# Extra indirect row gathers of varied row count and width on the GPSIMD queue, after the head gathers

A Trainium2 kernel in raw Bass, reviewed for correctness before it was run.

## The reference

~~~python
import numpy as np
import jax
import jax.numpy as jnp
def _softmax(x, axis=-1):
    return jax.nn.softmax(x, axis=axis)
def _gelu(x):
    return jax.nn.gelu(x, approximate=True)
def _silu(x):
    return jax.nn.silu(x)
def _sigmoid(x):
    return jax.nn.sigmoid(x)
def _layernorm(x, axis=-1, eps=1e-05):
    m = jnp.mean(x, axis=axis, keepdims=True)
    v = jnp.var(x, axis=axis, keepdims=True)
    return (x - m) / jnp.sqrt(v + eps)
def _scatter_add(tgt, idx, src, axis=0):
    return tgt.at[idx].add(src)
def _segment_sum(src, seg, n):
    return jax.ops.segment_sum(src, seg, n)
kernel_name = 'mk_gnn_preln_d1_gnn_r8_a41c92'
def setup_inputs(seed: int=0):
    np.random.seed(seed)
    _w = jnp.asarray
    def _rec_inputs():
        import jax
        import jax.numpy as jnp
        _gk = jax.random.key(seed)
        x = -0.0005121 + 1.001 * jax.random.normal(jax.random.fold_in(_gk, 1), (12500, 64), jnp.float32)
        src = jax.random.randint(jax.random.fold_in(_gk, 2), (200000,), 0, 12500, jnp.int32)
        dst = jnp.minimum((12500 * jax.random.uniform(jax.random.fold_in(_gk, 3), (200000,)) ** 2.0).astype(jnp.int32), 99999)
        _o = jnp.argsort(dst, stable=True)
        src = src[_o]
        dst = dst[_o]
        edge_type_64 = jax.random.randint(jax.random.fold_in(_gk, 12), (200000,), 0, 64, jnp.int32)
        edge_weight1 = jax.random.uniform(jax.random.fold_in(_gk, 13), (200000, 1), jnp.float32, 0.0, 0.999998)
        return (x, src, dst, edge_type_64, edge_weight1)
    x, src, dst, edge_type_64, edge_weight1 = _rec_inputs()
    def _L0_gnn_setup():
        import jax, jax.numpy as jnp
        import numpy as np
        N_NODES = 6250
        N_EDGES = 200000
        IN_F = 64
        OUT_F = 64
        NUM_RELS = 64
        NUM_BASES = 64
        BN_EPS = 1e-05
        key = jax.random.key(seed)
        ks = jax.random.split(key, 12)
        node_feats = jax.random.normal(ks[0], (N_NODES, IN_F), dtype=jnp.float32)
        src = jax.random.randint(ks[1], (N_EDGES,), 0, N_NODES, dtype=jnp.int32)
        dst = jax.random.randint(ks[2], (N_EDGES,), 0, N_NODES, dtype=jnp.int32)
        etype = jax.random.randint(ks[3], (N_EDGES,), 0, NUM_RELS, dtype=jnp.int32)
        norm = jax.random.uniform(ks[4], (N_EDGES, 1), dtype=jnp.float32)
        basis = jax.random.normal(ks[5], (NUM_BASES, IN_F, OUT_F), dtype=jnp.float32) * (1.0 / np.sqrt(IN_F))
        comp = jax.random.normal(ks[6], (NUM_RELS, NUM_BASES), dtype=jnp.float32) * (1.0 / np.sqrt(NUM_BASES))
        bias = jnp.zeros((OUT_F,), dtype=jnp.float32)
        res_w = jax.random.normal(ks[7], (OUT_F, IN_F), dtype=jnp.float32) * (1.0 / np.sqrt(IN_F))
        res_b = jnp.zeros((OUT_F,), dtype=jnp.float32)
        gamma = jnp.ones((OUT_F,), dtype=jnp.float32)
        beta = jnp.zeros((OUT_F,), dtype=jnp.float32)
        return {'node_feats': node_feats, 'src': src, 'dst': dst, 'etype': etype, 'norm': norm, 'basis': basis, 'comp': comp, 'bias': bias, 'res_w': res_w, 'res_b': res_b, 'gamma': gamma, 'beta': beta}
    _L0_gnn_all = _L0_gnn_setup()
    _L0_gnn_in = {k: v for k, v in _L0_gnn_all.items() if k in ('basis', 'comp', 'bias', 'res_w', 'res_b', 'gamma', 'beta')}
    del _L0_gnn_all
    return {'x': x, 'src': src, 'dst': dst, 'edge_type_64': edge_type_64, 'edge_weight1': edge_weight1, 'L0_gnn_basis': _L0_gnn_in['basis'], 'L0_gnn_comp': _L0_gnn_in['comp'], 'L0_gnn_bias': _L0_gnn_in['bias'], 'L0_gnn_res_w': _L0_gnn_in['res_w'], 'L0_gnn_res_b': _L0_gnn_in['res_b'], 'L0_gnn_gamma': _L0_gnn_in['gamma'], 'L0_gnn_beta': _L0_gnn_in['beta']}
def reference(x, src, dst, edge_type_64, edge_weight1, L0_gnn_basis, L0_gnn_comp, L0_gnn_bias, L0_gnn_res_w, L0_gnn_res_b, L0_gnn_gamma, L0_gnn_beta):
    import jax
    import jax.numpy as jnp
    def _L0_gnn_ref(node_feats, src, dst, etype, norm, basis, comp, bias, res_w, res_b, gamma, beta):
        import jax, jax.numpy as jnp
        import numpy as np
        N_NODES = 6250
        N_EDGES = 200000
        IN_F = 64
        OUT_F = 64
        NUM_RELS = 64
        NUM_BASES = 64
        BN_EPS = 1e-05
        N = node_feats.shape[0]
        R = comp.shape[0]
        W = jnp.einsum('rb,bio->rio', comp, basis)
        msg = node_feats[src] * norm
        seg = etype.astype(jnp.int32) * N + dst
        s = jax.ops.segment_sum(msg, seg, num_segments=R * N)
        s = s.reshape(R, N, -1)
        h = jnp.einsum('rni,rio->no', s, W) + bias
        h = jax.nn.relu(h)
        res = jax.nn.relu(node_feats @ res_w.T + res_b)
        y = h + res
        mean = jnp.mean(y, axis=0)
        var = jnp.var(y, axis=0)
        return (y - mean) * jax.lax.rsqrt(var + BN_EPS) * gamma + beta
    h = jnp.maximum(_layernorm(x, axis=-1), 0.0)
    x = x + _L0_gnn_ref(h, src, dst, edge_type_64, edge_weight1, L0_gnn_basis, L0_gnn_comp, L0_gnn_bias, L0_gnn_res_w, L0_gnn_res_b, L0_gnn_gamma, L0_gnn_beta)
    return x
_drawn_inputs = setup_inputs
def setup_inputs(seed=0):
    import zlib
    import numpy as np
    out = dict(_drawn_inputs(seed))
    spreads = {'L0_gnn_bias': (0.0, 0.278),
     'L0_gnn_res_b': (0.0, 0.1),
     'L0_gnn_gamma': (1.0, 0.2),
     'L0_gnn_beta': (0.0, 0.1)}
    factors = {}
    for name, (base, spread) in spreads.items():
        noise = np.random.default_rng([zlib.crc32(name.encode()), seed]).standard_normal(out[name].shape)
        drawn = base * np.exp(spread * noise) if base else spread * noise
        out[name] = jnp.asarray(drawn.astype(out[name].dtype))
    for name, factor in factors.items():
        out[name] = (out[name] * factor).astype(out[name].dtype)
    return out
~~~

## The kernel before

This version passed the check below.

Parts that the change does not touch are left out, as marked.

~~~python
import math
from contextlib import ExitStack
import concourse.bass as bass
from concourse import mybir
F32 = mybir.dt.float32
I32 = mybir.dt.int32
BF16 = mybir.dt.bfloat16
ALU = mybir.AluOpType
ACT = mybir.ActivationFunctionType
AX = mybir.AxisListType.X
P = 128
BANK = 512
LN_EPS = 1e-5
BN_EPS = 1e-5
GT = 8
GE = GT * P
CLS = 8
NZB = 4
ZT = 4
NZS = 4
NY = 26
NOH = 14
LNT = 14
HEAD = 504
HC = 4
HB = 8
NRING = 8
HEAD_ENDS = (204, 290, 355, 410, 459, HEAD)
HEAD_NODES = (5, 6, 7, 8, 8, 9)
SUM_NODES = 256
HALF = 32
NABS = 8
NHOH = 4
REL_STEP = 4
WIN_BLOCK = 19
WINS = (72, 84, 96, 112, 128, 144, 160)
WIN = max(WINS)
DONE_GROUP, DONE_NODES, DONE_STEP = 176, 9216, 5
def rgcn_kernel(nc, x, src, dst, etype, weight, basis, comp, bias, res_w, res_b, gamma, beta, out):
    N, F = x.shape
    E = src.shape[0]
    R = comp.shape[0]
    NT = math.ceil(N / P)
    LAST = N - (NT - 1) * P
    NQ = NT // 2
    NCH = math.ceil(NT * P / BANK)
    NCLS = R // CLS
    NG = math.ceil(E / GE)
    LE = E - (NG - 1) * GE
    NTILES = math.ceil(E / P)
    HG = HEAD // GT
    NGZ = NG - HG
    GA, GB = math.ceil(NGZ / 2), NGZ // 2
    EH = HEAD * P
    HR = HEAD // HC
    NHB = HEAD // HB
    NHK = len(HEAD_ENDS)
    NZT = NTILES - HEAD
    NLN = NT // LNT
    assert NLN + 2 == F // CLS + 1 and NT % 2 == 0 and NT % LNT == 0 and CLS * F == BANK and F == 64 and R == 2 * HALF
    assert 64 < GB <= GA <= P and HEAD % GT == 0 and HEAD % HB == 0 and HR <= P and len(WINS) * WIN_BLOCK == NGZ
    units = [(g, range(GT)) for g in range(NGZ - 1)] + [(NGZ - 1, range(NZT - (NGZ - 1) * GT))]
    seq = [(HEAD + g * GT + i, u, k, len(tiles)) for u, (g, tiles) in enumerate(units) for k, i in enumerate(tiles)]
    assert len(seq) == NZT
    unit_end = [n for n, (_, _, k, size) in enumerate(seq) if k == size - 1]
    def window(u):
        return WINS[u // WIN_BLOCK]
    chunk_of = [sum(t >= end for end in HEAD_ENDS) for t in range(HEAD)]
    chunk_from = (0,) + HEAD_ENDS[:-1]
    METAS = ["key", "lo", "hi", ("idx", 0), ("rel", 0), ("wgt", 0), ("idx", 1), ("rel", 1), ("wgt", 1), "hstats", "zstats"]
    METAS_AT = 4
    HKEYS_AT, ZROWS_AT = 2, 3
    EPI = 2 * BANK
    NEPI = math.ceil(NT * P / EPI)
    EPI_EARLY = DONE_NODES // EPI
# ... lines 76 to 79 left out
    DUMP = NT * P
    ROWS = DUMP + P
# ... lines 82 to 90 left out
    HEAD_FROM, HEAD_UNTIL = 4, unit_end[done_unit] - 2 * NOH
    sums, done = [], 0
    for t in range(NZT):
        sums.append(("tile", t))
        until = len(head_items) * (t + 1 - HEAD_FROM) // (HEAD_UNTIL - HEAD_FROM)
        while done < min(until, len(head_items)):
            sums.append(head_items[done])
            done += 1
    assert done == len(head_items)
    table = nc.dram_tensor("z_table", [NCLS * N * CLS, F], F32)
    accd = nc.dram_tensor("acc_rows", [ROWS, F], F32)
    hd = nc.dram_tensor("head_rows", [NHB, P, HB * F], F32)
    wd = nc.dram_tensor("w_full", [P, HALF * F], F32)
    with ExitStack() as ctx:
        def sb(name, shape, dt=F32):
            return ctx.enter_context(nc.sbuf_tensor(name, shape, dt))
        def sem(name):
            return ctx.enter_context(nc.semaphore(name))
        ARENA = NT * P + SUM_NODES + 16
        NCLEAR, NSC = math.ceil(ARENA / 2048), SUM_NODES * HALF // 2048
        acc = sb("acc", [P, ARENA])
        acc_i = acc[:, :].bitcast(I32)
        zr_f = acc[:, 0:4 * 2 * GE].rearrange("p (a c n) -> p a c n", a=4, c=2)
        zr_i = acc_i[:, 0:4 * 2 * GE].rearrange("p (a c n) -> p a c n", a=4, c=2)
# ... lines 115 to 128 left out
        hsq = rest(HB * F).rearrange("p (i f) -> p i f", f=F)
        wf = rest(HALF * F).rearrange("p (r f) -> p r f", f=F)
        ab = rest(NABS * 2 * F).rearrange("p (s a f) -> p s a f", s=NABS, f=F)
        hoh = rest(NHOH * max(HEAD_NODES) * HALF).rearrange("p (s n) -> p s n", s=NHOH)
        wp = sb("wp", [P, 3, R + 1, F], BF16)
        shared = sb("shared", [P, max(NY * F + NOH * WIN, 4 * BANK + 2 * LNT * F)])
        rem = shared[:, 0:2 * BANK].rearrange("p (s n) -> p s n", s=2)
        sq = shared[:, 2 * BANK:2 * BANK + 2 * LNT * F].rearrange("p (s t f) -> p s t f", s=2, f=F)
        xdup = shared[:, 2 * BANK + 2 * LNT * F:4 * BANK + 2 * LNT * F].rearrange("p (s t a f) -> p s t a f", s=2, a=2, f=F)
        base_h, span_h = (acc[0:1, k * HEAD:(k + 1) * HEAD] for k in range(2))
        ys = shared[:, 0:NY * F].rearrange("p (s f) -> p s f", f=F)
        oh = shared[:, NY * F:NY * F + NOH * WIN].rearrange("p (s n) -> p s n", n=WIN)
        gdstb, geq, gjunk = (shared[:, k * P:(k + 1) * P] for k in range(3))
        x2l = sb("x2l", [F, BANK], BF16)
        zst = sb("zst", [P, NZS, ZT, BANK])
        zflat = zst[:, :, :, :].rearrange("p s t n -> p (s t n)")
        wcopy = zst[:, NZS - 1, :, :].rearrange("p t n -> p (t n)").rearrange("p (r f) -> p r f", f=F)
        xo = zflat[:, 0:NT * F].rearrange("p (t f) -> p t f", f=F)
        sacc = zflat[:, 0:SUM_NODES * HALF]
        mom = sb("mom", [P, 4, NT])
        idx_all = sb("idx_all", [P, NG * GT], I32)
        rel_all = sb("rel_all", [P, NG * GT])
        wgt_all = sb("wgt_all", [P, NG * GT])
        hi_all = sb("hi_all", [P, HEAD])
        hsrc_i, hsrc_f = idx_all[:, HEAD:HEAD + HC * P], idx_all[:, HEAD:HEAD + HC * P].bitcast(F32)
        hmod_i = idx_all[:, HEAD + HC * P:HEAD + 2 * HC * P]
        hmask_f = hmod_i.bitcast(F32)
        hkey_f, hdst_i = rel_all[:, HEAD:HEAD + HC * P], rel_all[:, HEAD:HEAD + HC * P].bitcast(I32)
        hety_i = rel_all[:, HEAD + HC * P:HEAD + 2 * HC * P].bitcast(I32)
        hlo_f, hhi_f = (wgt_all[:, HEAD + k * HC * P:HEAD + (k + 1) * HC * P] for k in range(2))
        hspan = sb("hspan", [P, 2, HC])
        off_i = sb("off_i", [1, HEAD], I32)
        chunk_i = sb("chunk_i", [1, NHK], I32)
        chunk_f = sb("chunk_f", [1, NHK])
        over = sb("over", [1, 2 * NHK + len(WINS)])
        hm = sb("hm", [P, 2, 3, HB])
        hw = sb("hw", [P, 2, HB, 2])
        ident = sb("ident", [P, P])
        stack2 = sb("stack2", [P, F])
        ones = sb("ones", [P, P])
        lower = sb("lower", [P, P])
        iota = sb("iota", [P, max(HEAD_NODES) * HALF])
        dumprow = sb("dumprow", [P, 1])
        comp_sb = sb("comp_sb", [R, R])
        compT = sb("compT", [R, R])
        resw_sb = sb("resw_sb", [F, 2 * F])
        cols = sb("cols", [P, 4])
        gstat = sb("gstat", [P, 2, 3])
        base_i = sb("base_i", [1, NGZ], I32)
        flag_f = sb("flag_f", [1, 2])
        flag_i = sb("flag_i", [1, 1], I32)
        bst = sb("bst", [P, NEPI, 6])
        halves = sb("halves", [P, 2])
        bmv = sb("bmv", [P, 10])
        wmean = sb("wmean", [P, P])
        wdiff = sb("wdiff", [P, P])
        gdst = sb("gdst", [P, 2])
        gnum = sb("gnum", [P, 4])
        gidx = sb("gidx", [P, 1], I32)
        gsidx = sb("gsidx", [P, 1], I32)
        gy = sb("gy", [P, F])
        gyn = sb("gyn", [P, F])
        gsum = sb("gsum", [P, F])
        zps = ctx.enter_context(nc.psum_tensor("zps", [P, NZB, BANK], F32))
        aps = ctx.enter_context(nc.psum_tensor("aps", [P, 2, BANK], F32))
        mps = ctx.enter_context(nc.psum_tensor("mps", [P, 2, BANK], F32))
        mflat = mps[:, :, :].rearrange("p b n -> p (b n)")
        s_x = [sem(f"s_x{c}") for c in range(NLN)]
        s_small, s_basis = sem("s_small"), sem("s_basis")
        s_hsrc, s_hin = sem("s_hsrc"), sem("s_hin")
        s_zin = sem("s_zin")
        s_pad = sem("s_pad")
        s_cst, s_pc = sem("s_cst"), sem("s_pc")
        s_xc, s_sq, s_var, s_dev, s_ln = (sem(n) for n in ("s_xc", "s_sq", "s_var", "s_dev", "s_ln"))
        s_pz, s_ez, s_ed = sem("s_pz"), sem("s_ez"), sem("s_ed")
        s_p1, s_rem, s_p2 = sem("s_p1"), sem("s_rem"), sem("s_p2")
        s_dup = sem("s_dup")
        s_xo, s_xre = sem("s_xo"), sem("s_xre")
        s_zst = [sem(f"s_zst{k}") for k in range(NZS)]
        s_wcopy, s_wd, s_wf = sem("s_wcopy"), sem("s_wd"), sem("s_wf")
        s_hcast, s_hrow, s_hidx = sem("s_hcast"), sem("s_hrow"), sem("s_hidx")
        s_hg = [sem(f"s_hg{k}") for k in range(NRING)]
        s_hst = [sem(f"s_hst{k}") for k in range(NRING)]
        s_met, s_mt, s_me = sem("s_met"), sem("s_mt"), sem("s_me")
        s_flag = sem("s_flag")
        s_y = [sem(f"s_y{k}") for k in range(NY)]
        s_oh, s_agg, s_acc = sem("s_oh"), sem("s_agg"), sem("s_acc")
        s_hld = [sem(f"s_hld{k}") for k in range(2)]
        s_hc, s_hsq, s_hvar, s_hdev, s_hw, s_hrelu, s_hab = (
            sem(n) for n in ("s_hc", "s_hsq", "s_hvar", "s_hdev", "s_hw", "s_hrelu", "s_hab"))
        s_hoh, s_hagg, s_hadd, s_rel, s_flush, s_hout = (
            sem(n) for n in ("s_hoh", "s_hagg", "s_hadd", "s_rel", "s_flush", "s_hout"))
        s_dv, s_tail = sem("s_dv"), sem("s_tail")
        s_sum = sem("s_sum")
        s_g = {k: sem(f"s_g_{k}") for k in
               ("ld", "fix", "me", "zero", "clr", "bcast", "row", "idx", "y", "mul", "mm", "sum", "add", "back", "tp", "tc", "go")}
        s_e1, s_eh, s_ey, s_bst, s_st, s_sc, s_o, s_oc, s_out = (
            sem(n) for n in ("s_e1", "s_eh", "s_ey", "s_bst", "s_st", "s_sc", "s_o", "s_oc", "s_out"))
        s_cols = sem("s_cols")
        AHEAD = 2
        jobs = [("comp",), ("resw",)] + [("w", n) for n in range(F // CLS)]
        for c in range(NCH + AHEAD):
            jobs += [("x", c)] if c < NCH else []
            jobs += [("z", r, t) for t in range((c - AHEAD) * 4, min((c - AHEAD + 1) * 4, NT)) if c >= AHEAD for r in range(NCLS)]
        jobs += [("r", n) for n in range(NEPI)]
        at = {job: n for n, job in enumerate(jobs)}
        nth = {}
        emptied = {s_ez: 0, s_ed: 0}
        for job in jobs:
            by = s_ez if job[0] in ("comp", "z", "r") else s_ed
            emptied[by] += 1
            nth[job] = (by, emptied[by])
        splits = [job for job in jobs if nth[job][0] is s_ed]
        X0 = splits.index(("x", 0))
        order, steps = [], 0
        for n in range(len(splits)):
            wanted = 4 if n >= 3 else n + 1
            if n >= X0:
                wanted = 5 + n - X0
            while steps < min(wanted, NLN + 2):
                order.append(("norm", steps))
                steps += 1
            order.append(("split", n))
        act_order = list(order)
        for n in range(len(act_order) - 2, 0, -1):
            before, this, after = (act_order[n + d] for d in (-1, 0, 1))
            if this[0] == "norm" and before[0] == after[0] == "split" and after[1] > X0:
                act_order[n:n + 2] = [after, this]
        def bank_of(job):
            return zps[:, at[job] % NZB, :]
        NST = NCLS // ZT
        STORES = [(t, h) for t in range(NT) for h in range(NST)]
        zview = table[:, :].rearrange("(n r) f -> n (r f)", r=R)
        def head_due(n):
            return max(0, min(NHB, int((62 + 3.05 * n - 34) / (1.28 * HB))))
        def evac_done_of_store(n):
            return 1 + ZT * (n + 1)
        def table_landed(e):
            for k in range(NZS):
                e.wait_ge(s_zst[k], 16 * len(range(k, len(STORES), NZS)))
        def head_stored(e):
            for k in range(NRING):
                e.wait_ge(s_hst[k], 16 * len(range(k, NHB, NRING)))
        def fast_path_flag(e):
            e.wait_ge(s_flag, 1)
# ... lines 274 to 276 left out
        def _(e):
# ... lines 278 to 295 left out
            stored = 0
            for n, (t, h) in enumerate(STORES):
                if n == 0:
                    e.wait_ge(s_wcopy, 2 * F // CLS)
# ... lines 300 to 303 left out
                e.wait_ge(s_ez, evac_done_of_store(n))
                rows = LAST if t == NT - 1 else P
                e.dma_start(zview[t * P:t * P + rows, h * ZT * BANK:(h + 1) * ZT * BANK],
                            zst[0:rows, n % NZS, :, :].rearrange("p k n -> p (k n)")).then_inc(s_zst[n % NZS], 16)
            for b in range(stored, NHB):
                store_head(b)
            flag = fast_path_flag(e)
            with e.If(flag < 1):
                e.wait_ge(s_me, len(METAS))
                head_stored(e)
                whole = E // P
                for arr, to in ((src, idx_all), (dst, rel_all[:, :].bitcast(I32)), (etype, acc_i), (weight, wgt_all)):
                    e.dma_start(to[:, 0:whole], arr[0:whole * P].rearrange("(t p) -> p t", p=P),
                                allow_slow_non_contiguous=True).then_inc(s_g["ld"], 16)
# ... lines 318 to 322 left out
                av = accd[:, :].rearrange("(p t) f -> p (t f)", p=P)
                width = ROWS // P * F
                cuts = list(range(0, width, 2048)) + [width]
                for a, b in zip(cuts, cuts[1:]):
                    e.dma_start(av[:, a:b], zflat[:, 0:b - a]).then_inc(s_g["clr"], 16)
                e.wait_ge(s_g["add"], 16 * NTILES)
                e.wait_ge(s_g["clr"], 16 * (len(cuts) - 1))
                e.dma_start(xo, accd[0:NT * P, :].rearrange("(t p) f -> p t f", p=P)).then_inc(s_g["back"], 16)
                e.wait_ge(s_sum, 1)
            with e.Else():
                e.wait_ge(s_ez, emptied[s_ez])
                e.wait_ge(s_wd, 16)
                e.dma_start(wf.rearrange("p r f -> p (r f)"), wd[:, :]).then_inc(s_wf, 16)
                head_stored(e)
                for b in range(NHB):
                    if b >= 2:
                        e.wait_ge(s_hab, HB * (b - 1))
                    e.dma_start(hs[:, b % 2, :, :].rearrange("p i f -> p (i f)"), hd[b, :, :]).then_inc(s_hld[b % 2], 16)
                e.wait_ge(s_rel, NHK)
            table_landed(e)
            e.dma_start(xo[:, 0:NT - 1, :], xv).then_inc(s_xre, 16)
            e.dma_start(xo[0:LAST, NT - 1, :], x[(NT - 1) * P:N, :]).then_inc(s_xre, 16)
            ov = out[0:(NT - 1) * P, :].rearrange("(t p) f -> p t f", p=P)
            for n, t0 in enumerate(range(0, NT, 8)):
                t1 = min(t0 + 8, NT - 1)
                e.wait_ge(s_oc, n + 1)
                e.dma_start(ov[:, t0:t1, :], xo[:, t0:t1, :]).then_inc(s_out, 16)
            e.dma_start(out[(NT - 1) * P:N, :], xo[0:LAST, NT - 1, :]).then_inc(s_out, 16)
            e.wait_ge(s_out, 16 * (math.ceil(NT / 8) + 1))
        @block.gpsimd
        def _(e):
            e.memset(ident[:, :], 0.0).then_inc(s_pc, 1)
            e.memset(stack2[:, :], 0.0).then_inc(s_pc, 1)
            e.memset(lower[:, :], 0.0).then_inc(s_pc, 1)
            e.memset(ones[:, :], 1.0)
            e.wait_ge(s_pc, 3)
            e.affine_select(out=ident[:, :], in_=ident[:, :], compare_op=ALU.not_equal, fill=1.0,
                            base=0, pattern=[[-1, P]], channel_multiplier=1).then_inc(s_cst, 1)
            e.affine_select(out=lower[:, :], in_=lower[:, :], compare_op=ALU.is_ge, fill=1.0,
                            base=0, pattern=[[1, P]], channel_multiplier=-1).then_inc(s_cst, 1)
            e.affine_select(out=stack2[:, :], in_=stack2[:, :], compare_op=ALU.not_equal, fill=1.0,
                            base=0, pattern=[[-1, F]], channel_multiplier=1).then_inc(s_pc, 1)
            e.wait_ge(s_pc, 4)
            e.affine_select(out=stack2[:, :], in_=stack2[:, :], compare_op=ALU.not_equal, fill=1.0,
                            base=-F, pattern=[[-1, F]], channel_multiplier=1).then_inc(s_cst, 1)
            e.iota(iota[:, :], [[1, max(HEAD_NODES) * HALF]], base=0, channel_multiplier=0,
                   allow_small_or_imprecise_dtypes=True).then_inc(s_cst, 1)
            e.iota(dumprow[:, :], [[1, 1]], base=DUMP, channel_multiplier=1,
                   allow_small_or_imprecise_dtypes=True).then_inc(s_cst, 1)
            e.wait_ge(s_hidx, 1)
            for t in range(HEAD):
                b, i = divmod(t, HB)
                if i == 0 and b >= NRING:
                    e.wait_ge(s_hst[b % NRING], 16 * (b // NRING))
                e.indirect_dma_start(out=ring[:, b % NRING, i, :], out_offset=None, in_=x,
                                     in_offset=bass.IndirectOffsetOnAxis(ap=idx_all[:, t:t + 1], axis=0)
                                     ).then_inc(s_hg[b % NRING], 16)
            flag = fast_path_flag(e)
            table_landed(e)
            with e.If(flag < 1):
                e.wait_ge(s_g["me"], 1)
                e.wait_ge(s_g["clr"], 16 * math.ceil(ROWS // P * F / 2048))
                with e.Fori(0, NTILES) as t:
                    e.tensor_copy(gidx[:, :], idx_all[:, bass.ds(t, 1)]).then_inc(s_g["idx"], 1)
                    e.wait_ge(s_g["idx"], t + 1)
                    e.sem_inc(s_g["go"], 1)
                    e.indirect_dma_start(out=gy[:, :], out_offset=None, in_=table[:, :],
                                         in_offset=bass.IndirectOffsetOnAxis(ap=gidx[:, :], axis=0)).then_inc(s_g["y"], 16)
                    e.wait_ge(s_g["sum"], t + 1)
                    e.sem_inc(s_g["go"], 1)
                    e.indirect_dma_start(out=accd[:, :], out_offset=bass.IndirectOffsetOnAxis(ap=gsidx[:, :], axis=0),
                                         in_=gsum[:, :], in_offset=None, compute_op=ALU.add).then_inc(s_g["add"], 16)
                    e.wait_ge(s_g["add"], t * 16 + 16)
            with e.Else():
                e.wait_ge(s_me, len(METAS))
                for t, (col, _, _, _) in enumerate(seq):
                    if t >= NY:
                        e.wait_ge(s_agg, t - NY + 1)
                    e.indirect_dma_start(out=ys[:, t % NY, :], out_offset=None, in_=table[:, :],
                                         in_offset=bass.IndirectOffsetOnAxis(ap=idx_all[:, col:col + 1], axis=0)
                                         ).then_inc(s_y[t % NY], 16)
        @block.scalar
        def _(e):
            def head_rows(arr):
                return arr[0:EH].rearrange("(p n) -> p n", p=HR)
            e.dma_start(hsrc_i[0:HR, :], head_rows(src)).then_inc(s_hsrc, 16)
            e.dma_start(comp_sb[:, :], comp).then_inc(s_small, 16)
            e.dma_start(resw_sb[:, 0:F], res_w).then_inc(s_small, 16)
            e.dma_start(resw_sb[:, F:2 * F], res_w).then_inc(s_small, 16)
            e.dma_start(basis_sb, basis).then_inc(s_basis, 16)
            e.dma_start(hdst_i[0:HR, :], head_rows(dst)).then_inc(s_hin, 16)
            e.dma_start(hety_i[0:HR, :], head_rows(etype)).then_inc(s_hin, 16)
            e.dma_start(hlo_f[0:HR, :], head_rows(weight)).then_inc(s_hin, 16)
            for k, v in enumerate((bias, res_b, gamma, beta)):
                for h in range(2):
                    e.dma_start(cols[h * F:(h + 1) * F, k:k + 1], v.rearrange("(f a) -> f a", a=1)).then_inc(s_cols, 16)
            def take(job, to, frm):
                e.wait_ge(s_pz, at[job] + 1)
                e.activation(to, frm, ACT.Copy).then_inc(s_ez, 1)
            def square(c):
# ... lines 423 to 451 left out
            def products(c):
                for n in range(c * BANK // P * NST, min((c + 1) * BANK // P, NT) * NST):
                    t, h = STORES[n]
                    rows = LAST if t == NT - 1 else P
                    if n == NZS - 1:
                        e.wait_ge(s_wd, 16)
                    if n >= NZS:
                        e.wait_ge(s_zst[n % NZS], 16 * (n // NZS))
                    for i in range(ZT):
                        job = ("z", h * ZT + i, t)
                        take(job, zst[0:rows, n % NZS, i, :], bank_of(job)[0:rows, :])
            take(("comp",), compT[:, :], bank_of(("comp",))[0:R, 0:R])
            for kind, n in act_order:
# ... lines 465 to 485 left out
            with e.If(flag >= 1):
# ... lines 487 to 489 left out
                head_stored(e)
                e.wait_ge(s_me, len(METAS))
                for a in range(0, ARENA, 2048):
                    clear(acc[:, a:min(a + 2048, ARENA)]).then_inc(s_acc, 1)
# ... lines 494 to 496 left out
                for kind, n, *_ in sums:
# ... lines 498 to 517 left out
                    elif kind == "flush" and n + 1 < NHK:
                        e.wait_ge(s_rel, n + 1)
                        for a in range(0, SUM_NODES * HALF, 2048):
                            clear(sacc[:, a:a + 2048]).then_inc(s_flush, 1)
            for n, w in enumerate(epi_width):
                e.wait_ge(s_e1, n + 1)
                e.activation(acc[:, n * EPI:n * EPI + w], zps[:, n % NZB, 0:w], ACT.Relu, bias=cols[:, 0:1]).then_inc(s_eh, 1)
            e.wait_ge(s_st, 4)
            e.activation(bmv[:, 4:5], bmv[:, 3:4], ACT.Sqrt).then_inc(s_st, 1)
            e.wait_ge(s_st, 9)
            for n, w in enumerate(epi_width):
                y = acc[:, n * EPI:n * EPI + w]
                e.activation(y, y, ACT.Identity, scale=bmv[:, 6:7], bias=bmv[:, 8:9]).then_inc(s_sc, 1)
        @block.vector
        def _(e):
# ... lines 533 to 544 left out
            def centre(c):
                t0, t1 = c * LNT, (c + 1) * LNT
                e.wait_ge(s_x[c], 32 if c == NLN - 1 else 16)
                link(e.tensor_reduce(mom[:, 0, t0:t1], xr[:, t0:t1, :], AX, ALU.add))
                link(e.tensor_scalar(mom[:, 1, t0:t1], mom[:, 0, t0:t1], 1.0 / F, None, ALU.mult))
                e.tensor_tensor(xr[:, t0:t1, :], xr[:, t0:t1, :],
                                mom[:, 1, t0:t1].unsqueeze(2).broadcast_to([P, LNT, F]), ALU.subtract).then_inc(s_xc, 1)
# ... lines 552 to 599 left out
            def stats_of_head():
# ... lines 601 to 604 left out
                link(e.engine_nop())
                for k, (a, b) in enumerate(zip(chunk_from, HEAD_ENDS)):
                    e.tensor_reduce(over[:, k:k + 1], span_h[:, a:b], AX, ALU.max)
                    link(e.tensor_reduce(chunk_f[:, k:k + 1], base_h[:, a:b], AX, ALU.min))
                    link(e.tensor_scalar(base_h[:, a:b], base_h[:, a:b], chunk_f[:, k:k + 1], float(HALF), ALU.subtract, ALU.mult))
                    link(e.tensor_reduce(over[:, NHK + k:NHK + k + 1], base_h[:, a:b], AX, ALU.max))
                    e.tensor_scalar(over[:, k:k + 1], over[:, k:k + 1], float(HEAD_NODES[k] - 1), None, ALU.subtract)
                    link(e.tensor_scalar(over[:, NHK + k:NHK + k + 1], over[:, NHK + k:NHK + k + 1],
                                         float((SUM_NODES - HEAD_NODES[k]) * HALF), None, ALU.subtract))
                e.tensor_copy(chunk_i[:, :], chunk_f[:, :])
                link(e.tensor_copy(off_i[:, :], base_h))
            def stats_of_groups():
                e.tensor_copy(base_i[:, :], mps[0:1, 0, 0:NGZ])
                e.tensor_reduce(flag_f[:, 0:1], mps[0:1, 0, DONE_GROUP - HG:NGZ], AX, ALU.min)
                for k, w in enumerate(WINS):
                    at_k = 2 * NHK + k
                    last = e.tensor_reduce(over[:, at_k:at_k + 1], mps[0:1, 1, k * WIN_BLOCK:(k + 1) * WIN_BLOCK], AX, ALU.max)
                last.then_inc(s_me, 1)
                e.wait_ge(s_me, len(METAS))
                for k, w in enumerate(WINS):
                    at_k = 2 * NHK + k
                    last = e.tensor_scalar(over[:, at_k:at_k + 1], over[:, at_k:at_k + 1], float(w - 1), None, ALU.subtract)
                link(last)
                link(e.tensor_scalar(flag_f[:, 0:1], flag_f[:, 0:1], float(DONE_NODES), None, ALU.is_ge))
                link(e.tensor_reduce(flag_f[:, 1:2], over[:, :], AX, ALU.max))
                e.scalar_tensor_tensor(out=flag_i[:, :], in0=flag_f[:, 1:2], scalar=0.0, in1=flag_f[:, 0:1],
# ... lines 631 to 635 left out
            def keys_of_head():
# ... lines 637 to 639 left out
                link(e.tensor_tensor(hspan[0:HR, 1, :], hspan[0:HR, 1, :], hspan[0:HR, 0, :], ALU.subtract))
                e.tensor_scalar(hmod_i[0:HR, :], hety_i[0:HR, :], HALF - 1, None, ALU.bitwise_and)
                link(e.tensor_tensor(tiles_of(hkey_f), tiles_of(hdst_i), base_of_tiles(), ALU.subtract))
                link(e.scalar_tensor_tensor(out=hkey_f[0:HR, :], in0=hkey_f[0:HR, :], scalar=float(HALF), in1=hmod_i[0:HR, :],
                                            op0=ALU.mult, op1=ALU.add))
                link(e.tensor_scalar(hmask_f[0:HR, :], hety_i[0:HR, :], float(HALF), None, ALU.is_ge))
                link(e.tensor_tensor(hhi_f[0:HR, :], hlo_f[0:HR, :], hmask_f[0:HR, :], ALU.mult))
                e.tensor_tensor(hlo_f[0:HR, :], hlo_f[0:HR, :], hhi_f[0:HR, :], ALU.subtract).then_inc(s_met, 1)
            def rows_of_table(ch, g):
                e.wait_ge(s_zin, 16 * 19)
                e.tensor_reduce(gstat[0:g, ch, 0:1], dst_i[0:g, ch, :], AX, ALU.min)
                link(e.tensor_reduce(gstat[0:g, ch, 1:2], dst_i[0:g, ch, :], AX, ALU.max))
                e.tensor_scalar(rel_f[0:g, ch, :], dst_i[0:g, ch, :], gstat[0:g, ch, 0:1], None, ALU.subtract)
                e.tensor_tensor(gstat[0:g, ch, 2:3], gstat[0:g, ch, 1:2], gstat[0:g, ch, 0:1], ALU.subtract)
                e.scalar_tensor_tensor(out=idx_f[0:g, ch, :], in0=src_i[0:g, ch, :], scalar=float(R),
# ... lines 655 to 669 left out
            for kind, *n in order:
# ... lines 671 to 680 left out
                else:
# ... lines 682 to 689 left out
                    if ZROWS_AT <= c < ZROWS_AT + 2:
                        rows_of_table(c - ZROWS_AT, (GA, GB)[c - ZROWS_AT])
                    if METAS_AT + AHEAD <= c < METAS_AT + AHEAD + len(METAS):
                        take_meta(c - METAS_AT - AHEAD)
            def moments(n):
# ... lines 695 to 705 left out
            with e.If(flag < 1):
                e.wait_ge(s_g["ld"], 16 * 11)
                e.memset(wgt_all[E % P:P, NTILES - 1:NTILES], 0.0)
                e.tensor_copy(rel_all[:, 0:NTILES], rel_all[:, 0:NTILES].bitcast(I32))
                link(e.scalar_tensor_tensor(out=idx_all[:, 0:NTILES], in0=idx_all[:, 0:NTILES], scalar=float(R),
                                            in1=acc_i[:, 0:NTILES], op0=ALU.mult, op1=ALU.add), s_g["fix"])
# ... lines 712 to 715 left out
                with e.Fori(0, NTILES) as t:
                    e.tensor_copy(gdst[:, 0:1], rel_all[:, bass.ds(t, 1)])
                    e.tensor_copy(gdst[:, 1:2], wgt_all[:, bass.ds(t, 1)]).then_inc(s_g["mul"], 1)
                    e.wait_ge(s_g["mul"], t * 4 + 1)
                    e.tensor_scalar(gdstb[:, :], ones[:, :], gdst[:, 0:1], None, ALU.mult).then_inc(s_g["bcast"], 1)
                    e.wait_ge(s_g["row"], t + 1)
                    e.tensor_scalar(geq[:, :], mps[:, 0, 0:P], gdst[:, 0:1], None, ALU.is_equal).then_inc(s_g["mul"], 1)
                    e.tensor_tensor(gnum[:, 1:2], dumprow[:, :], gdst[:, 0:1], ALU.subtract)
                    e.wait_ge(s_g["mul"], t * 4 + 2)
                    e.scalar_tensor_tensor(out=gjunk[:, :], in0=geq[:, :], scalar=1.0, in1=lower[:, :],
                                           op0=ALU.mult, op1=ALU.mult, accum_out=gnum[:, 0:1]).then_inc(s_g["mul"], 1)
                    e.wait_ge(s_g["mul"], t * 4 + 3)
                    e.tensor_scalar(gnum[:, 2:3], gnum[:, 0:1], 0.0, None, ALU.is_gt).then_inc(s_g["mul"], 1)
                    e.wait_ge(s_g["mul"], t * 4 + 4)
                    e.wait_ge(s_g["idx"], t + 1)
                    e.scalar_tensor_tensor(out=gsidx[:, :], in0=gnum[:, 1:2], scalar=gnum[:, 2:3], in1=gdst[:, 0:1],
                                           op0=ALU.mult, op1=ALU.add)
                    e.wait_ge(s_g["y"], t * 16 + 16)
                    e.tensor_scalar(gyn[:, :], gy[:, :], gdst[:, 1:2], None, ALU.mult).then_inc(s_g["tc"], 1)
                    e.wait_ge(s_g["mm"], t + 1)
                    e.tensor_copy(gsum[:, :], mps[:, 1, 0:F]).then_inc(s_g["sum"], 1)
# ... lines 737 to 743 left out
            with e.Else():
                regs = [[e.alloc_register(f"off{k}_{i}") for i in range(HB)] for k in range(2)]
                added = [0]
                def add_up(u):
                    added[0] += 1
                    base = e.value_load(base_i[0:1, u:u + 1], min_val=0, max_val=N - 1)
                    e.wait_ge(s_agg, unit_end[u] + 1)
                    e.wait_ge(s_acc, u + NCLEAR)
                    win = acc[:, bass.ds(base, window(u))]
                    e.tensor_tensor(win, win, aps[:, u % 2, 0:window(u)], ALU.add).then_inc(s_acc, 1)
                def add_head(t):
# ... lines 755 to 759 left out
                    e.wait_ge(s_flush, NSC * (chunk_of[t] + 1))
                    win = sacc[:, bass.ds(off, w)]
                    e.tensor_tensor(win, win, mps[:, t % 2, 0:w], ALU.add).then_inc(s_hadd, 1)
                for kind, t, *_ in sums:
                    if kind == "tile":
                        col, u, k, size = seq[t]
                        w = window(u)
                        if t >= NOH:
                            e.wait_ge(s_agg, t - NOH + 1)
                        e.tensor_scalar(oh[:, t % NOH, 0:w], iota[:, 0:w], rel_all[:, col:col + 1], wgt_all[:, col:col + 1],
                                        ALU.is_equal, ALU.mult).then_inc(s_oh, 1)
                        if k == size - 1 and u >= 1:
# ... lines 772 to 774 left out
                    elif kind == "centre":
                        b = t
                        rows = hs[:, b % 2, :, :]
                        e.load(regs[b % 2], off_i[0:1, b * HB:(b + 1) * HB])
                        e.wait_ge(s_hld[b % 2], 16 * (b // 2 + 1))
                        link(e.tensor_reduce(hm[:, b % 2, 0, :], rows, AX, ALU.add), s_tail)
                        link(e.tensor_scalar(hm[:, b % 2, 0, :], hm[:, b % 2, 0, :], 1.0 / F, None, ALU.mult), s_tail)
                        e.tensor_tensor(rows, rows, hm[:, b % 2, 0, :].unsqueeze(2).broadcast_to([P, HB, F]),
                                        ALU.subtract).then_inc(s_hc, 1)
                    elif kind == "spread":
# ... lines 785 to 795 left out
                    elif kind == "head":
                        w = HEAD_NODES[chunk_of[t]] * HALF
                        if t >= NHOH:
                            e.wait_ge(s_hagg, t - NHOH + 1)
                        e.tensor_scalar(hoh[:, t % NHOH, 0:w], iota[:, 0:w], rel_all[:, t:t + 1], None,
                                        ALU.is_equal).then_inc(s_hoh, 1)
                        if t not in chunk_from:
# ... lines 803 to 805 left out
                    elif kind == "flush":
                        base = e.value_load(chunk_i[0:1, t:t + 1], min_val=0, max_val=N - 1)
                        e.wait_ge(s_rel, t + 1)
                        e.wait_ge(s_acc, NCLEAR + added[0])
                        win = acc[0:F, bass.ds(base, SUM_NODES)]
                        e.tensor_tensor(win, win, zps[0:F, NZB - 1, 0:SUM_NODES], ALU.add).then_inc(s_hout, 1)
                        e.wait_ge(s_hout, t + 1)
                add_up(len(units) - 1)
                e.wait_ge(s_acc, len(units) + NCLEAR)
                e.engine_nop().then_inc(s_sum, 1)
            for n in range(EPI_EARLY, NEPI):
                moments(n)
            upper = (NQ - 1) * P + LAST
            for h, nodes, sign in ((0, N - upper, 1.0), (1, upper, -1.0)):
                for to, factor in ((wmean, nodes / N), (wdiff, sign)):
                    for k in range(2):
                        e.tensor_scalar(to[h * F:(h + 1) * F, k * F:(k + 1) * F], stack2[h * F:(h + 1) * F, :], factor, None, ALU.mult)
            e.wait_ge(s_bst, NEPI)
            e.bn_aggr(halves[:, :], bst[:, :, :].rearrange("p a b -> p (a b)")).then_inc(s_st, 1)
# ... lines 825 to 829 left out
            e.wait_ge(s_st, 3)
            e.tensor_scalar(bmv[:, 3:4], bmv[:, 3:4], BN_EPS, None, ALU.add).then_inc(s_st, 1)
            e.wait_ge(s_st, 5)
            e.wait_ge(s_cols, 16 * 8)
# ... lines 834 to 1015 left out
_INS = ["x", "src", "dst", "edge_type_64", "edge_weight1", "L0_gnn_basis", "L0_gnn_comp", "L0_gnn_bias",
        "L0_gnn_res_w", "L0_gnn_res_b", "L0_gnn_gamma", "L0_gnn_beta"]
def kernel(**inputs):
# ... lines 1019 to 1023 left out
    for name in _INS:
# ... lines 1025 to 1028 left out
        args.append(nc.dram_tensor(f"in_{name}", a.shape, mybir.dt.from_np(a.dtype), kind="ExternalInput").ap())
    shape = inputs["x"].shape
    args.append(nc.dram_tensor("out_x", shape, F32, kind="ExternalOutput").ap())
# ... lines 1032 to 1035 left out
~~~

## The change

The change issues thirteen small indirect gathers from `x` with different row counts and row widths, so that the cost of an indirect DMA can be seen as a function of its shape. A new `lane_i` column supplies the indices 0 to 127, and the gathered rows land in slots of `ys`, which the real table gathers overwrite later. The queue waits for all thirteen on `s_probe` before it goes on to the flag and the table. The rest of the computation is meant to stay as it was.

~~~diff
--- before.py
+++ after.py
@@ -29,8 +29,9 @@
 HEAD_NODES = (5, 6, 7, 8, 8, 9)
 SUM_NODES = 256
 HALF = 32
 NABS = 8
+PROBES = ((127, 64), (126, 64), (124, 64), (120, 64), (113, 64), (112, 64), (96, 64), (64, 64), (16, 64), (4, 64), (128, 128), (128, 16), (128, 2))
 NHOH = 4
 REL_STEP = 4
 WIN_BLOCK = 19
 WINS = (72, 84, 96, 112, 128, 144, 160)
@@ -167,8 +168,9 @@
         stack2 = sb("stack2", [P, F])
         ones = sb("ones", [P, P])
         lower = sb("lower", [P, P])
         iota = sb("iota", [P, max(HEAD_NODES) * HALF])
+        lane_i = sb("lane_i", [P, 1], I32)
         dumprow = sb("dumprow", [P, 1])
         comp_sb = sb("comp_sb", [R, R])
         compT = sb("compT", [R, R])
         resw_sb = sb("resw_sb", [F, 2 * F])
@@ -224,8 +226,9 @@
                ("ld", "fix", "me", "zero", "clr", "bcast", "row", "idx", "y", "mul", "mm", "sum", "add", "back", "tp", "tc", "go")}
         s_e1, s_eh, s_ey, s_bst, s_st, s_sc, s_o, s_oc, s_out = (
             sem(n) for n in ("s_e1", "s_eh", "s_ey", "s_bst", "s_st", "s_sc", "s_o", "s_oc", "s_out"))
         s_cols = sem("s_cols")
+        s_probe, s_probe_i = sem("s_probe"), sem("s_probe_i")
         AHEAD = 2
         jobs = [("comp",), ("resw",)] + [("w", n) for n in range(F // CLS)]
         for c in range(NCH + AHEAD):
             jobs += [("x", c)] if c < NCH else []
@@ -368,16 +371,23 @@
             e.iota(iota[:, :], [[1, max(HEAD_NODES) * HALF]], base=0, channel_multiplier=0,
                    allow_small_or_imprecise_dtypes=True).then_inc(s_cst, 1)
             e.iota(dumprow[:, :], [[1, 1]], base=DUMP, channel_multiplier=1,
                    allow_small_or_imprecise_dtypes=True).then_inc(s_cst, 1)
+            e.iota(lane_i[:, :], [[1, 1]], base=0, channel_multiplier=1).then_inc(s_probe_i, 1)
+            e.wait_ge(s_probe_i, 1)
             e.wait_ge(s_hidx, 1)
             for t in range(HEAD):
                 b, i = divmod(t, HB)
                 if i == 0 and b >= NRING:
                     e.wait_ge(s_hst[b % NRING], 16 * (b // NRING))
                 e.indirect_dma_start(out=ring[:, b % NRING, i, :], out_offset=None, in_=x,
                                      in_offset=bass.IndirectOffsetOnAxis(ap=idx_all[:, t:t + 1], axis=0)
                                      ).then_inc(s_hg[b % NRING], 16)
+            for k, (rows, width) in enumerate(PROBES):
+                e.indirect_dma_start(out=ys[0:rows, 2 * k:2 * k + 2, :].rearrange("p s f -> p (s f)")[:, 0:width], out_offset=None,
+                                     in_=x.rearrange("n f -> (n f)").rearrange("(n f) -> n f", f=width),
+                                     in_offset=bass.IndirectOffsetOnAxis(ap=lane_i[0:rows, :], axis=0)).then_inc(s_probe, 16)
+            e.wait_ge(s_probe, 16 * len(PROBES))
             flag = fast_path_flag(e)
             table_landed(e)
             with e.If(flag < 1):
                 e.wait_ge(s_g["me"], 1)
~~~

## The check

The check is the build for the chip, then a run in the instruction-level simulator with its race detector on. The run must end, and the outputs must be finite and agree with the reference within bounds. The ways it can end:

A. it passes
B. a data race: two accesses to the same memory (SBUF, PSUM or DRAM) that nothing orders, a PSUM bank conflict among them
C. a semaphore race: a wait that different increments can meet, or an increment or clear that is not ordered with a wait and can change what the wait sees
D. deadlock or hang: instructions wait on each other for ever, whether the build finds the cycle, the simulator stops, or the run times out
E. NaN or inf turns up in an output or on the way
F. wrong values: finite, but they differ from the reference by more than the check allows
G. a read of memory that was never written or still holds another tile's data, or an access out of bounds
H. the build refuses the kernel: no space, an operand or instruction that the hardware rules do not allow, or a check of the builder such as low-precision accumulation
I. the chip stops the program with an error

## The review, before the run

**Destination of the new gathers (least trusted).** The probes write `ys[0:rows, 2 * k:2 * k + 2, :]`, and `ys` is `shared[:, 0:NY * F]`, columns 0 to 1663. That memory is not private to `ys`. `rem` is `shared[:, 0:2 * BANK]`, columns 0 to 1023, and `sq` starts at column 1024. Both belong to the normalise and split phase on ScalarE and VectorE.

Before the change, the first writer of `ys` came after `fast_path_flag(e)` and `table_landed(e)`. All table stores had landed by then, so every split was over. The probes are placed before both waits.

**What orders the probes.** The only waits ahead of them that follow the split phase are the ring waits, `e.wait_ge(s_hst[b % NRING], 16 * (b // NRING))`. `NHB` is 504/8 = 63, so the last block is 62, and it waits for the store of block 54.

`head_due(n)` is int((28 + 3.05n)/10.24). It gives 54 at n = 175 and 55 at n = 176. The sync queue therefore appears to issue head store 54 just before the `s_ez` wait of table store 176. The loop body there is partly hidden, but the visible `s_ez` wait and table store come after it.

The inherited guarantee is then `s_ez >= 1 + 4*176 = 705`, meaning everything evacuated through t = 87, the end of chunk 21.

**What is left unordered.** NT = 98 and NCH = 25, so the last split is `("x", 24)`. The job list runs x 23, z of chunk 21, x 24, z of chunk 22. Nothing in the chain to store 54 needs x 24's split to be finished: its transpose comes after the last z job of chunk 21.

That split should write its remainder into `rem` and read it back for the next bf16 piece, as `s_p1`, `s_rem` and `s_p2` suggest. It covers 256 columns of one `rem` slot:
- Slot 0 is columns 0 to 255, hit by probes 0 and 1 (127 and 126 rows).
- Slot 1 is columns 512 to 767, hit by probes 4 and 5 (113 and 112 rows).

Either slot collides. By the author's own pacing model, head gathers end near 34 + 1.28*504 = 679 µs, while x 24 is split near 600 µs. The bytes are probably dead by then and values would survive. That is timing, not a semaphore, and a detector that follows ordering would object.

**Checked and found safe.**
- `sq` against probes 8 to 12: the last norm step covers tiles 84 to 97 and must precede x 21. Chunk 21's evacuation follows that, so this part is ordered.
- `oh` starts at column 1664 and does not overlap. `xdup` starts at column 2816.
- Later `ys` gathers come after `e.wait_ge(s_probe, 16 * len(PROBES))` on the same queue. They fully rewrite each slot before TensorE reads it.
- Semaphores: 13 increments of 16 make 208, with one wait at the full total. `s_probe_i` gets 1 and is waited at 1. `s_cst` and `s_pc` counts are unchanged. About 135 semaphores are in use.
- `lane_i` is written by iota and awaited before it serves as an offset.
- Shapes: 13 probes × 2 slots = 26 = NY, and the widest row, 128, fills two slots. 800000 elements divide by 64, 128, 16 and 2. Index 127 is in range for every view.
- `x` is only read. `lane_i` costs 4 bytes per partition before padding.
- Numerics: no probed value is consumed.
- Deadlock: the probes depend on nothing that waits for them in a cycle. They only delay the flag.

**Chances.** A 13%, B 78%, C 1%, D 1%, E 1%, F 2%, G 1%, H 2%, I 1%.

Forecast: B

## The result

The version failed with a data race.

~~~text
RaceCondition: Single-core race (core 0)
WRITE(shared) without proper synchronization with prior op READ(shared) which is DVE instruction #283, but this WRITE is only synchronized with DVE instructions through #281. The current op is SDMA packets on SWDGE queue 0 (qPoolDynamic) engines 0 (#504 on engine 0).
Prior Instruction I-11431 : DVE TensorTensor wait:S[s_dv]>=91 out=[dt.bfloat16@res_set+24064:[[25600, 64], [1, 512]]] in=[dt.float32@shared_set:[[3904, 64], [1, 512]], dt.bfloat16@x2l_set:[[512, 64], [1, 512]]] op=AluOpType.subtract  update:S[s_xo]++1
Current Instruction I-2408 :  PL DMACopy out=[dt.float32@shared_set:[[3904, 127], [1, 64]]] in=[dt.float32@in_x_set:[[64, 12500], [1, 64]], dt.int32@lane_i_set:[[1, 127], [1, 1]], R[Pool_last_index_2406]] queue=qPoolDynamic mode=Copy oob_is_err=True cce_op=AluOpType.bypass single_packet=False ant_dge_precooked=False  update:S[s_probe]+=16
~~~

## The repair

A later version passed the same check. Against the failing version:

~~~diff
--- before.py
+++ after.py
@@ -376,18 +376,20 @@
             e.wait_ge(s_probe_i, 1)
             e.wait_ge(s_hidx, 1)
             for t in range(HEAD):
                 b, i = divmod(t, HB)
                 if i == 0 and b >= NRING:
                     e.wait_ge(s_hst[b % NRING], 16 * (b // NRING))
                 e.indirect_dma_start(out=ring[:, b % NRING, i, :], out_offset=None, in_=x,
                                      in_offset=bass.IndirectOffsetOnAxis(ap=idx_all[:, t:t + 1], axis=0)
                                      ).then_inc(s_hg[b % NRING], 16)
+            e.wait_ge(s_xo, NCH)
+            e.wait_ge(s_p2, X0 + NCH)
             for k, (rows, width) in enumerate(PROBES):
                 e.indirect_dma_start(out=ys[0:rows, 2 * k:2 * k + 2, :].rearrange("p s f -> p (s f)")[:, 0:width], out_offset=None,
                                      in_=x.rearrange("n f -> (n f)").rearrange("(n f) -> n f", f=width),
                                      in_offset=bass.IndirectOffsetOnAxis(ap=lane_i[0:rows, :], axis=0)).then_inc(s_probe, 16)
             e.wait_ge(s_probe, 16 * len(PROBES))
             flag = fast_path_flag(e)
             table_landed(e)
             with e.If(flag < 1):
                 e.wait_ge(s_g["me"], 1)
~~~

## Why

**The fault.** The probes write `ys[0:rows, 2 * k:2 * k + 2, :]`. `ys` is `shared[:, 0:NY * F]`, columns 0 to 1663 of a buffer that is 3904 columns wide. `rem` is `shared[:, 0:2 * BANK]`, columns 0 to 1023 of the same buffer. VectorE still reads `rem` during the split phase, and no wait on the GPSIMD queue orders the last of those reads before the probes.

**The pair in the message.** The current instruction writes `[[3904, 127], [1, 64]]` and reads `x` as `[[64, 12500], [1, 64]]`. That is probe 0, `(127, 64)`, on columns 0 to 63.

The prior instruction is a VectorE subtract that reads `shared_set` as `[[3904, 64], [1, 512]]` with no offset. That is slot 0 of `rem`, columns 0 to 511 on 64 partitions. The two overlap on partitions 0 to 63, columns 0 to 63. It is a write after a read: the read had already run in the simulation, but no semaphore put it first. The DMA was synchronised with VectorE only through #281, and the read is #283.

**Why the order falls short.** In the old version `table_landed(e)` stood before every write to `ys`. All table stores had then landed, so all splits were over. The probes come before that wait.

What they inherit comes from the ring waits. Block 62 needs seven stores in its slot, the last being block 54. `head_due` gives 54 at n = 175 and 55 at n = 176. The last `s_ez` wait before store 54 therefore seems to be `s_ez >= 705`, which covers z through t = 87, the end of chunk 21. The exact place of the head stores is in lines left out.

The job order is x 23, z of chunk 21, x 24, z of chunk 22. Four-bank reuse should make TensorE, whose code is left out, wait until x 23's bank is emptied, which is counted on `s_ed`. Nothing visible in that chain waits on `s_xo` for x 22, x 23 or x 24, and `s_xo` is what the reported read increments.

**The repair.** `e.wait_ge(s_xo, NCH)` waits for 25 increments. The reported subtract carries `s_xo++`. If each of the 25 chunks adds one, which the lines left out would show, this is the full total and the wait orders the reported read before probe 0.

`e.wait_ge(s_p2, X0 + NCH)` waits for 9 + 25 = 34. The nine earlier splits are `resw` and eight `w` jobs, so this is one count per split. It appears to cover the step that makes the second bf16 piece, which would be the other reader of `rem`. That code is left out, and whether the first wait alone would pass was not run.

The waits add real ordering and do not merely silence the detector. `PROBES`, `lane_i` and the probe loop are the same in both versions and play no part in the repair.

**Not settled.** The chunk of the reported read is not pinned. The output offset 24064 is 47·512 in a row of 50·512. Two planes of 25 chunks would make it chunk 22, and interleaved pieces would make it chunk 23. Neither layout gives chunk 24. The run stopped at the first conflict, so later ones are not shown.

## On a chip

It could do harm: the Trainium skill's architecture overview says engines synchronise only through semaphores and that unsynchronised access to the same memory is a real hazard, so an early probe would replace part of a remainder in `rem` with rows of `x`, and a bf16 piece made from it afterwards would be wrong. In the simulated run the read came first, and the pacing constants in `head_due` suggest a wide margin, so the harm depends on timing; no chip run is shown.

## The review in hindsight

The forecast was right, and two steps decided it. One was laying `ys` over `rem` column by column. The other was seeing that "The probes are placed before both waits", then working out how far the ring waits reach: store 54, `s_ez` 705, chunk 21.

One step was too narrow: "Nothing in the chain to store 54 needs x 24's split to be finished". It took x 24 as the only open split and gave its remainder as 256 columns. The tool reports a 512-column read of slot 0, and its output offset fits chunk 22 or 23 under the simple layouts, not 24. Chunks 22 and 23 were passed over without a check. Chunk 23's transpose precedes z of chunk 21, but z of chunk 21 does not use its third piece, and an emptied bank says nothing about later reads of `rem`.

The overlap was also understated. With 512 columns, slot 0 meets probes 0 to 3, not only 0 and 1. None of this changes the letter, and probe 0 against slot 0 was among the pairs named.

## What to carry to other kernels

When a change writes a buffer earlier than before, list every name carved from the same memory and find what used to order their last reads and writes. Here a wait on the table stores did that work, and the new writes were placed ahead of it. A count that says a PSUM bank was emptied does not say that the SBUF copy taken from it has been read. For each earlier reader and writer of those bytes, check that something which orders its last use first stands ahead of the new write, such as a wait on a semaphore which that access itself increments, at a count that includes its last use.
